# A change to a kernel

A Trainium2 kernel in Tile for eight cores. Each change is traced through the code before it is run; then its result is given, and at the end why.

## The inputs

From the reference program:

~~~python
kernel_name = 'mk_flamingo_gated_d2_seqx_r4_f7f0a2'
~~~

The reference program's inputs, by name, type and shape, before any split over the cores:

~~~text
x: bfloat16 [8, 256, 256]
ctx_1024: bfloat16 [8, 120, 256]
mask_Bx1x1xS2_ff0: bfloat16 [8, 1, 1, 120]
g_xattn: bfloat16 [2]
g_ffn: bfloat16 [2]
L0_xattn_Wq: bfloat16 [256, 256]
L0_xattn_bq: bfloat16 [256]
L0_xattn_Wk: bfloat16 [256, 256]
L0_xattn_bk: bfloat16 [256]
L0_xattn_Wv: bfloat16 [256, 256]
L0_xattn_bv: bfloat16 [256]
L0_xattn_Wo: bfloat16 [256, 256]
L0_xattn_bo: bfloat16 [256]
L0_ffn_router_w: bfloat16 [256, 8]
L0_ffn_w_gate: bfloat16 [8, 256, 688]
L0_ffn_w_up: bfloat16 [8, 256, 688]
L0_ffn_w_down: bfloat16 [8, 688, 256]
L1_xattn_Wq: bfloat16 [256, 256]
L1_xattn_bq: bfloat16 [256]
L1_xattn_Wk: bfloat16 [256, 256]
L1_xattn_bk: bfloat16 [256]
L1_xattn_Wv: bfloat16 [256, 256]
L1_xattn_bv: bfloat16 [256]
L1_xattn_Wo: bfloat16 [256, 256]
L1_xattn_bo: bfloat16 [256]
L1_ffn_router_w: bfloat16 [8, 256]
L1_ffn_w1_all: bfloat16 [8, 256, 256]
L1_ffn_w2_all: bfloat16 [8, 256, 256]
~~~

## The kernel

This version passes the check below.

~~~python
from concourse import bass, mybir
from concourse.libnrt import get_dma_mask_from_physical, logical_to_physical_core_id
from concourse.libnrt import PhysicalAddress
F32 = mybir.dt.float32
BF = mybir.dt.bfloat16
HF = mybir.dt.float16
ACT = mybir.ActivationFunctionType
ALU = mybir.AluOpType
AX = mybir.AxisListType
POOL = mybir.EngineType.Pool
ALL8 = ("core_a", "core_b", "hbm")
P = 128
NK = 120
I0 = 688
HS = 1.0 / 64
PE, DVE, ACTE, POOL_ = "pe", "dve", "act", "pool"
LAT = {"pe": 0.19, "dve": 0.17, "act": 0.16, "pool": 0.17}
class Buf:
    def __init__(self, make=None, ring=None, psum=False, ready=0.0, tile=None):
        self.make, self.ring, self.psum, self.ready, self.tile = make, ring, psum, ready, tile
        self.writer, self.readers, self.users, self.pending = None, [], [], 0
    def __getitem__(self, i):
        if self.tile is None:
            self.tile = self.make()
        return self.tile[i]
class Plan:
    def __init__(self, rings):
        self.ops, self.rings, self.prio = [], rings, 0
    def op(self, eng, dur, fn, r=(), w=()):
        o = dict(eng=eng, dur=dur, fn=fn, prio=(self.prio, len(self.ops)), deps=set(), ready=0.0, new=[], bufs=set())
        for b in r:
            o["ready"] = max(o["ready"], b.ready)
            if b.writer is not None:
                o["deps"].add(b.writer)
            if b.psum:
                o["deps"].update(b.readers)
        for b in w:
            if b.writer is not None:
                o["deps"].add(b.writer)
            elif b.ring and not b.users:
                o["new"].append(b)
            o["deps"].update(b.readers)
        i = len(self.ops)
        for b in r:
            b.readers.append(i)
        for b in w:
            b.writer, b.readers = i, []
        for b in list(r) + list(w):
            if i not in b.users:
                b.users.append(i)
            o["bufs"].add(b)
        o["deps"].discard(i)
        self.ops.append(o)
        return o
    def order(self):
        ops = self.ops
        n = len(ops)
        end = [None] * n
        left = [len(o["deps"]) for o in ops]
        outs = [[] for _ in ops]
        for i, o in enumerate(ops):
            for d in o["deps"]:
                outs[d].append(i)
            for b in o["bufs"]:
                b.pending = len(b.users)
        free = {PE: 0.0, DVE: 0.0, ACTE: 0.0, POOL_: 0.0}
        slots = {k: [0.0] * v for k, v in self.rings.items()}
        rel = {}
        avail = {e: [] for e in free}
        for i, o in enumerate(ops):
            if not left[i]:
                avail[o["eng"]].append(i)
        seq = []
        def ready(i):
            o = ops[i]
            t = o["ready"]
            for d in o["deps"]:
                p = ops[d]
                t = max(t, end[d] + (0.06 if p["eng"] == o["eng"] and p["eng"] != PE else
                                     0.0 if p["eng"] == o["eng"] else LAT[p["eng"]]))
            for b in o["new"]:
                if not slots[b.ring]:
                    return None
                t = max(t, min(slots[b.ring]))
            return t
        while len(seq) < n:
            best = None
            for e, lst in avail.items():
                cand = [(max(t, free[e]), i) for i in lst for t in (ready(i),) if t is not None]
                if not cand:
                    continue
                t0 = min(c[0] for c in cand)
                t, i = min((c for c in cand if c[0] <= t0 + 0.03), key=lambda c: ops[c[1]]["prio"])
                if best is None or t < best[0]:
                    best = (t, i)
            assert best is not None, [(i, o["eng"], o["prio"], [b.ring for b in o["new"]]) for e in avail.values() for i in e for o in (ops[i],)]
            t, i = best
            o = ops[i]
            avail[o["eng"]].remove(i)
            for b in o["new"]:
                slots[b.ring].remove(min(slots[b.ring]))
            end[i] = t + o["dur"]
            o["start"] = t
            free[o["eng"]] = end[i]
            for b in o["bufs"]:
                b.pending -= 1
                rel[b] = max(rel.get(b, 0.0), end[i] + LAT[o["eng"]])
                if b.ring and not b.pending:
                    slots[b.ring].append(rel[b])
            for k in outs[i]:
                left[k] -= 1
                if not left[k]:
                    avail[ops[k]["eng"]].append(k)
            seq.append(i)
        return sorted(seq, key=lambda i: (ops[i]["start"], i))
    def emit(self, warm, windows):
        t = 0.6
        for i in self.order():
            o = self.ops[i]
            if o["eng"] == PE:
                while t < o["start"] - 0.25:
                    if any(a <= t < b for a, b in windows):
                        warm()
                    t += 0.216 if t < 5.2 else 0.135
                t = o["start"] + o["dur"] * (1.9 if t < 5.2 else 1.0)
            o["fn"]()
def input_shard_spec():
    return {
        "x": (ALL8, None, None),
        "ctx_1024": (ALL8, None, None),
        "mask_Bx1x1xS2_ff0": (ALL8, None, None, None),
    }
def kernel(tc, ins, outs):
    nc = tc.nc
    V, S, G, T = nc.vector, nc.scalar, nc.gpsimd, nc.tensor
    out = outs[0]
    with (
        tc.sbuf_pool(name="const", bufs=1) as cp,
        tc.sbuf_pool(name="work", bufs=2) as wp,
        tc.psum_pool(name="attn", bufs=4) as ap,
        tc.psum_pool(name="ffn", bufs=3) as fp,
        tc.psum_pool(name="acc", bufs=1) as dp,
    ):
        rings = {"a": 4, "f": 3, "d": 1}
        plan = Plan(rings)
        op = plan.op
        def psum(pool, shape, dt=F32):
            pl = {"a": ap, "f": fp, "d": dp}[pool]
            return Buf(lambda: pl.tile(shape, dt, tag=pool, name="ps_" + pool), ring=pool, psum=True)
        def work(tag, shape, dt, bufs=2):
            rings[tag] = bufs
            return Buf(lambda: wp.tile(shape, dt, tag=tag, name=tag, bufs=bufs), ring=tag)
        def const(name, shape, dt):
            return Buf(tile=cp.tile(shape, dt, name=name))
        clock = {"t": 1.2, "sync": 0.3, "scalar": 0.3, "gpsimd": 0.9}
        def load(buf, sel, src, eng, n):
            getattr(nc, eng).dma_start(sel, src)
            clock[eng] += 0.57
            clock["t"] = max(clock["t"], clock[eng] + (0.9 if eng != "gpsimd" else 0.6)) + max(n / 340e3, 0.02)
            buf.ready = max(buf.ready, clock["t"] + (0.6 if eng != "gpsimd" else 2.3))
        W = {}
        def load_w(key, name, eng):
            W[key] = const(name, [P, 2, 256], BF)
            load(W[key], W[key][:], ins[name][:, :].rearrange("(c p) n -> p c n", p=P), eng, 131072)
        X = const("X", [P, 2, 256], BF)
        load(X, X[:], ins["x"][:, :, :].rearrange("o (t p) d -> p (o t) d", p=P), "sync", 131072)
        ctx = const("ctx", [NK, 256], BF)
        load(ctx, ctx[:], ins["ctx_1024"][0, :, :], "scalar", 61440)
        load_w("k0", "L0_xattn_Wk", "sync")
        load_w("q0", "L0_xattn_Wq", "scalar")
        mhalf = const("mhalf", [P, 1], F32)
        V.memset(mhalf[:], -0.5)
        S.activation(cp.tile([P, 1], F32, name="tbl")[:], mhalf[:], ACT.Tanh)
        ident = const("ident", [P, P], BF)
        V.memset(ident[:], 0.0)
        G.affine_select(out=ident[:], in_=ident[:], compare_op=ALU.not_equal, fill=1.0, base=0,
                        pattern=[[-1, P]], channel_multiplier=1)
        ident.ready = 1.4
        brow = [const(f"brow{l}", [3, 256], BF) for l in range(2)]
        borow = [const(f"borow{l}", [1, 256], BF) for l in range(2)]
        mB = const("mB", [P, NK], BF)
        gin = const("gin", [P, 4], BF)
        RW0 = const("RW0", [P, 2, 8], BF)
        RW1r = const("RW1r", [8, 256], BF)
        def load_bias(l, i, eng):
            load(brow[l], brow[l][i:i + 1, :], ins[f"L{l}_xattn_b{'qkv'[i]}"][:].unsqueeze(0), eng, 512)
        load_bias(0, 1, "gpsimd")
        load_bias(0, 0, "gpsimd")
        load_bias(0, 2, "gpsimd")
        brow[0].ready = 3.6
        load(mB, mB[:], ins["mask_Bx1x1xS2_ff0"][0, 0, 0, :].partition_broadcast(P), "sync", 61440)
        load_w("v0", "L0_xattn_Wv", "scalar")
        load_w("o0", "L0_xattn_Wo", "sync")
        load(gin, gin[:, 0:2], ins["g_xattn"][:].partition_broadcast(P), "scalar", 20000)
        load(gin, gin[:, 2:4], ins["g_ffn"][:].partition_broadcast(P), "scalar", 20000)
        load(borow[0], borow[0][:], ins["L0_xattn_bo"][:].unsqueeze(0), "sync", 512)
        load(RW0, RW0[:], ins["L0_ffn_router_w"][:, :].rearrange("(c p) e -> p c e", p=P), "sync", 37000)
        WG, WU, WD, WD4, WD5 = [], [], [], [], []
        def load_pair(p):
            e = 2 * p
            for lst, w, n in ((WG, "L0_ffn_w_gate", "WG"), (WU, "L0_ffn_w_up", "WU")):
                t = const(f"{n}{p}", [P, 4, I0], BF)
                load(t, t[:], ins[w][e:e + 2, :, :].rearrange("e (k p) n -> p (e k) n", p=P), "sync", 704512)
                lst.append(t)
            wd = ins["L0_ffn_w_down"]
            d = const(f"WD{p}", [P, 2, 4, 256], BF)
            for i in range(2):
                load(d, d[:, i], wd[e + i, 0:512, :].rearrange("(c p) n -> p c n", p=P), "sync", 262144)
            d4 = const(f"WD4{p}", [112, 2, 256], BF)
            load(d4, d4[:], wd[e:e + 2, 512:624, :].rearrange("e p n -> p e n"), "sync", 114688)
            d5 = const(f"WD5{p}", [P, 256], BF)
            for i in range(2):
                load(d5, d5[64 * i:64 * i + 64, :], wd[e + i, 624:688, :], "sync", 32768)
            WD.append(d)
            WD4.append(d4)
            WD5.append(d5)
        load_pair(0)
        load_pair(1)
        for n, k in (("L1_xattn_Wk", "k1"), ("L1_xattn_Wq", "q1"), ("L1_xattn_Wv", "v1"), ("L1_xattn_Wo", "o1")):
            load_w(k, n, "sync")
        for i in range(3):
            load_bias(1, i, "sync")
        load(borow[1], borow[1][:], ins["L1_xattn_bo"][:].unsqueeze(0), "sync", 512)
        load(RW1r, RW1r[:], ins["L1_ffn_router_w"][:, :], "sync", 4096)
        load_pair(2)
        load_pair(3)
        W1 = const("W1", [P, 8, 2, 256], BF)
        W2 = const("W2", [P, 8, 2, 256], BF)
        for e in range(0, 8, 4):
            for wt, n in ((W1, "L1_ffn_w1_all"), (W2, "L1_ffn_w2_all")):
                load(wt, wt[:, e:e + 4].rearrange("p e k n -> p (e k) n"),
                     ins[n][e:e + 4, :, :].rearrange("e (k p) n -> p (e k) n", p=P), "sync", 524288)
        ones = const("ones", [P, P], BF)
        V.memset(ones[:], 1.0)
        dummy = const("dummy", [P, 256], BF)
        V.memset(dummy[:], 0.0)
        KF, KM, VA, WQ, WO, bcol = [None, None], [None, None], [None, None], [None, None], [None, None], [None, None]
        for l in range(2):
            KM[l] = const(f"KM{l}", [P, 2, 2, NK], BF)
            KF[l] = const(f"KF{l}", [P, 2, 8, P], BF)
            V.memset(KF[l][:], 0.0)
            VA[l] = const(f"VA{l}", [NK, 16, 17], HF)
            V.memset(VA[l][:, :, 16:17], 1.0)
        EV = [cp.tile([P, 7, 256], BF, name=f"EV{t}") for t in range(2)]
        def pe(n, cols):
            return n * (cols * 0.000515 + 0.003)
        def dve(n):
            return 0.067 + n / 960.0
        def dve2(n):
            return 0.067 + n / 1920.0
        def act(n):
            return 0.053 + n / 1200.0
        def pool(n):
            return 0.13 + 0.0019 * n
        def layernorm(x, xb):
            st, mv = work("bnst", [P, 6], F32), work("bnmv", [P, 2], F32)
            ve, rs = work("ve", [P, 1], F32), work("rs", [P, 1], F32)
            xn = work("xn", [P, 256], HF)
            op(DVE, 0.335, lambda: V.bn_stats(st[:], x()), [xb], [st])
            op(DVE, 0.075, lambda: V.bn_aggr(mv[:], st[:]), [st], [mv])
            op(DVE, 0.07, lambda: V.tensor_scalar(ve[:], mv[:, 1:2], 1e-5, None, op0=ALU.add), [mv], [ve])
            op(POOL_, 0.505, lambda: G.tensor_tensor(rs[:], ve[:], mhalf[:], op=ALU.pow), [ve, mhalf], [rs])
            op(DVE, 0.323, lambda: V.tensor_scalar(xn[:], x(), mv[:, 0:1], rs[:], op0=ALU.subtract, op1=ALU.mult),
               [xb, mv, rs], [xn])
            return xn
        def transposed(xn, pl):
            ps = psum(pl, [P, 2, P], HF)
            xt = work("xT", [P, 2, P], HF, 4)
            def f():
                for c in range(2):
                    T.transpose(ps[:, c, :], xn[:, c * P:(c + 1) * P], identh[:])
            op(PE, pe(2, 128), f, [xn, identh], [ps])
            op(DVE, 0.2, lambda: V.tensor_copy(xt[:], ps[:]), [ps], [xt])
            return xt
        def bias_cols(l):
            tp = psum("a", [P, 2, 4], BF)
            bcol[l] = const(f"bcol{l}", [P, 2, 3], F32)
            def f():
                for c in range(2):
                    T.transpose(tp[:, c, 0:3], brow[l][:, c * P:(c + 1) * P], ident[0:3, 0:3])
            op(PE, pe(2, 10), f, [brow[l], ident], [tp])
            op(DVE, 0.07, lambda: V.tensor_copy(bcol[l][:], tp[:, :, 0:3]), [tp], [bcol[l]])
        def kv_setup(l, wk, wv):
            kps = psum("a", [P, 2, NK])
            vps = psum("a", [NK, 256])
            def fk():
                for g in range(2):
                    for c in range(2):
                        T.matmul(kps[:, g, :], lhsT=wk[:, c, g * P:(g + 1) * P], rhs=ctxT[:, c, :],
                                 start=c == 0, stop=c == 1)
            def fv():
                for c in range(2):
                    T.matmul(vps[:], lhsT=ctxT[:, c, :], rhs=wv[:, c, :], start=c == 0, stop=c == 1)
            op(PE, pe(4, NK), fk, [wk, ctxT], [kps])
            bm = const(f"bm{l}", [P, 2, 2], F32)
            op(DVE, 0.07, lambda: V.tensor_tensor(bm[:], bcol[l][:, :, 1:2].to_broadcast([P, 2, 2]),
                                                  pm[:].unsqueeze(1).to_broadcast([P, 2, 2]), op=ALU.mult),
               [bcol[l], pm], [bm])
            for g in range(2):
                for par in range(2):
                    op(ACTE, 0.34, lambda g=g, par=par: S.activation(
                        KM[l][:, g, par, 0:NK], kps[:, g, :], ACT.Identity, bias=bm[:, g, par:par + 1],
                        scale=pm[:, par:par + 1]), [kps, bm, pm], [KM[l]])
            for j in range(4):
                r = slice(32 * j, 32 * j + 32)
                op(POOL_, 0.6, lambda r=r, j=j: G.tensor_copy(KF[l][r, :, 2 * j:2 * j + 2, 0:NK], KM[l][r]),
                   [KM[l]], [KF[l]])
            op(PE, pe(2, 256), fv, [wv, ctxT], [vps])
            op(ACTE, act(256), lambda: S.copy(VA[l][:, :, 0:16], vps[:].rearrange("k (h r) -> k h r", r=16)),
               [vps], [VA[l]])
        def attention(l, x, xb, xt, name, pl):
            qps = psum(pl, [P, 2, P])
            qt = work("QT", [P, 2, P], HF)
            def fq():
                for g in range(2):
                    for c in range(2):
                        T.matmul(qps[:, g, :], lhsT=WQ[l][:, c, g * P:(g + 1) * P], rhs=xt[:, c, :],
                                 start=c == 0, stop=c == 1)
            op(PE, pe(4, 128), fq, [WQ[l], xt], [qps])
            op(DVE, dve(256), lambda: V.tensor_tensor(qt[:], qps[:], bcol[l][:, :, 0:1].to_broadcast([P, 2, P]),
                                                      op=ALU.add), [qps, bcol[l]], [qt])
            nmx, pt = [], []
            sall = [psum(pl, [P, 4, NK]) for j in range(4)]
            def fm(js):
                for j in js:
                    T.matmul(sall[j][:].rearrange("p a k -> p (a k)"), lhsT=ones[32 * j:32 * j + 1, :],
                             rhs=mneg[32 * j:32 * j + 1, :, :].rearrange("p a k -> p (a k)"),
                             start=True, stop=False)
            if l == 0:
                for js in ((0, 1), (2,), (3,)):
                    op(PE, pe(1, 480), lambda js=js: fm(js), [mneg, ones, KM[l], VA[l], xt], [sall[j] for j in js])
            for j in range(4):
                sps = sall[j]
                nm = work(f"nmx{j}", [P, 4], BF)
                def fs(j=j, sps=sps):
                    r = slice(32 * j, 32 * j + 32)
                    for g in range(2):
                        T.matmul(sps[:, 2 * g:2 * g + 2, :], lhsT=qt[r, g, :], rhs=KM[l][r, g, :, 0:NK],
                                 start=l == 1, stop=l == 1 or g == 1)
                op(PE, pe(2, 80), fs, [qt, KM[l]], [sps])
                op(DVE, 0.565, lambda nm=nm, sps=sps: V.tensor_reduce(out=nm[:], in_=sps[:], axis=AX.X, op=ALU.max,
                                                                      negate=True), [sps], [nm])
                nmx.append(nm)
            for j in range(4):
                sps = psum(pl, [P, 4, P])
                def fs(j=j, sps=sps):
                    for a in range(4):
                        T.matmul(sps[:, a, :], lhsT=nmx[j][:, a:a + 1].to_broadcast([P, P]), rhs=ident[:],
                                 start=a == 0, stop=False)
                    for a in range(4):
                        T.matmul(sps[:, a, :], lhsT=KF[l][:, a // 2, 2 * j + a % 2, :], rhs=qt[:, a // 2, :],
                                 start=False, stop=a == 3)
                op(PE, pe(8, 128), fs, [nmx[j], ident, KF[l], qt], [sps])
                p_ = work(f"PT{j}", [NK, 4, P], HF)
                def fe(sps=sps, p_=p_):
                    if l == 0:
                        S.activation(p_[:], sps[0:NK, :, :], ACT.Exp, scale=0.25, bias=mcol[0:NK, :])
                    else:
                        S.activation(p_[:], sps[0:NK, :, :], ACT.Exp, scale=0.25)
                op(ACTE, act(512) + (0.093 if l == 0 else 0), fe, [sps] + ([mcol] if l == 0 else []), [p_])
                pt.append(p_)
            ops = psum(pl, [P, 16, 17])
            for j in range(4):
                def fo(j=j):
                    for a in range(4):
                        h = 8 * (a // 2) + 2 * j + a % 2
                        T.matmul(ops[:, h, :], lhsT=pt[j][:, a, :], rhs=VA[l][:, h, :], start=True, stop=True)
                op(PE, 0.11, fo, [pt[j], VA[l]], [ops])
            rec = work("rec", [P, 16, 1], F32)
            on = work("on", [P, 16, 16], HF)
            op(DVE, 0.17, lambda: V.reciprocal(rec[:], ops[:, :, 16:17]), [ops], [rec])
            op(DVE, dve(256), lambda: V.tensor_tensor(on[:], ops[:, :, 0:16], rec[:].to_broadcast([P, 16, 16]),
                                                      op=ALU.mult), [ops, rec], [on])
            tps = psum(pl, [P, 2, P], HF)
            ot = work("OT", [P, 2, P], HF)
            def ft():
                onf = on[:].rearrange("p h r -> p (h r)")
                for c in range(2):
                    T.transpose(tps[:, c, :], onf[:, c * P:(c + 1) * P], identh[:])
            op(PE, pe(2, 128), ft, [on, identh], [tps])
            op(DVE, dve(256), lambda: V.tensor_tensor(ot[:], tps[:], bcol[l][:, :, 2:3].to_broadcast([P, 2, P]),
                                                      op=ALU.add), [tps, bcol[l]], [ot])
            aps = psum(pl, [P, 256])
            op(PE, pe(1, 256), lambda: T.matmul(aps[:], lhsT=ones[0:1, :], rhs=borow[l][:], start=True, stop=False),
               [ones, borow[l], on], [aps])
            def fa():
                for c in range(2):
                    T.matmul(aps[:], lhsT=ot[:, c, :], rhs=WO[l][:, c, :], start=False, stop=c == 1)
            op(PE, pe(2, 256), fa, [ot, WO[l]], [aps])
            x1 = const(f"x1_{name}", [P, 256], F32)
            op(DVE, 0.4, lambda: V.scalar_tensor_tensor(out=x1[:], in0=aps[:], scalar=tg[:, l:l + 1], in1=x(),
                                                        op0=ALU.mult, op1=ALU.add), [aps, tg, xb], [x1])
            return x1
        def router(l, xt, rw, pl):
            lps = psum(pl, [P, 8])
            mx, nm = work("mx", [P, 8], F32), work("nm", [P, 1], F32)
            e, z = work("e", [P, 8], F32), work("z", [P, 1], F32)
            em, s2 = work("em", [P, 8], F32), work("s2", [P, 1], F32)
            rs, c = work("rr", [P, 1], F32), work("c", [P, 8], HF)
            def fl():
                for k in range(2):
                    T.matmul(lps[:], lhsT=xt[:, k, :], rhs=rw[:, k, :], start=k == 0, stop=k == 1)
            op(PE, 0.06, fl, [xt, rw], [lps])
            op(DVE, 0.073, lambda: V.max(mx[:], lps[:]), [lps], [mx])
            op(DVE, 0.07, lambda: V.tensor_scalar(nm[:], mx[:, 0:1], -1.0, None, op0=ALU.mult), [mx], [nm])
            op(ACTE, 0.2, lambda: S.activation(e[:], lps[:], ACT.Exp, bias=nm[:], accum_out=z[:]),
               [lps, nm], [e, z])
            op(DVE, 0.135, lambda: V.scalar_tensor_tensor(out=em[:], in0=lps[:], scalar=mx[:, 1:2], in1=e[:],
                                                          op0=ALU.is_ge, op1=ALU.mult, accum_out=s2[:]),
               [lps, mx, e], [em, s2])
            if l == 0:
                op(DVE, 0.07, lambda: V.scalar_tensor_tensor(out=s2[:], in0=z[:], scalar=1e-6, in1=s2[:],
                                                             op0=ALU.mult, op1=ALU.add), [z, s2], [s2])
            op(DVE, 0.08, lambda: V.reciprocal(rs[:], s2[:]), [s2], [rs])
            op(DVE, 0.13, lambda: V.tensor_scalar(c[:], em[:], rs[:], None, op0=ALU.mult), [em, rs], [c])
            cB = []
            for q in range(2):
                ps = psum(pl, [P, 4, P])
                t = work(f"cB{q}", [P, 4, P], HF)
                def fb(q=q, ps=ps):
                    for i in range(4):
                        T.matmul(ps[:, i, :], lhsT=c[:, 4 * q + i:4 * q + i + 1].to_broadcast([P, P]), rhs=identh[:],
                                 start=True, stop=True)
                op(PE, pe(4, 128), fb, [c, identh], [ps])
                op(ACTE, act(512), lambda t=t, ps=ps: S.copy(t[:], ps[:]), [ps], [t])
                cB.append(t)
            return cB
        def scaled_x(xt, cB, e):
            xe = work("xe", [P, 2, P], HF, 6)
            t = cB[e // 4]
            op(POOL_, 0.625, lambda: G.tensor_tensor(xe[:], xt[:], t[:, e % 4:e % 4 + 1, :].to_broadcast([P, 2, P]),
                                                     op=ALU.mult), [xt, t], [xe])
            return xe
        GP, UP = [None] * 4, [None] * 4
        def proj_op(ps, i, w, wb, xb):
            def f():
                for k in range(2):
                    T.matmul(ps[:, i, :], lhsT=w(k), rhs=xb[:, k, :], start=k == 0, stop=k == 1)
            op(PE, pe(2, 128), f, [wb, xb], [ps])
        def ffn0(half, xt, cB, x1, dst):
            acc = psum("d", [P, 256])
            first = [True]
            def down(hb, h, wb, w, last=False):
                def f(first=first[0]):
                    T.matmul(acc[:], lhsT=h(), rhs=w, start=first, stop=last)
                first[0] = False
                op(PE, pe(1, 256), f, [hb, wb], [acc])
            for p in range(4):
                wg, wu = WG[p], WU[p]
                if GP[p] is None:
                    for lst, w, n in ((GP, wg, "G"), (UP, wu, "U")):
                        t = const(f"{n}P{p}", [P, 2, 2, 64], BF)
                        op(DVE, 0.135, lambda t=t, w=w: V.tensor_copy(
                            t[:], w[:, :, 624:688].rearrange("p (e k) n -> p k e n", k=2)), [w], [t])
                        lst[p] = t
                hs = []
                late = half == 0 and p == 0
                xes = [xt if late else scaled_x(xt, cB, 2 * p + i) for i in range(2)]
                for i in range(2):
                    gps, ups = psum("f", [P, 4, P]), psum("f", [P, 4, P])
                    for a in range(4):
                        proj_op(gps, a, lambda k, i=i, a=a, wg=wg: wg[:, 2 * i + k, a * P:a * P + P], wg, xt)
                    t, a_ = work("tnh", [P, 4, P], F32), work("sg", [P, 4, P], HF)
                    uc, h = work("uc", [P, 4, P], HF), work(f"h{half}", [P, 4, P], HF, 4)
                    op(ACTE, act(512), lambda t=t, g=gps: S.activation(t[:], g[:], ACT.Tanh, scale=0.5), [gps], [t])
                    op(DVE, dve(512), lambda t=t, g=gps, a_=a_: V.scalar_tensor_tensor(
                        out=a_[:], in0=t[:], scalar=1.0, in1=g[:], op0=ALU.add, op1=ALU.mult), [t, gps], [a_])
                    for a in range(4):
                        proj_op(ups, a, lambda k, i=i, a=a, wu=wu: wu[:, 2 * i + k, a * P:a * P + P], wu, xes[i])
                    op(ACTE, act(512), lambda uc=uc, u=ups: S.activation(uc[:], u[:], ACT.Copy, scale=HS / 2),
                       [ups], [uc])
                    if i == 0:
                        op(POOL_, 1.12, lambda h=h, a_=a_, uc=uc: G.tensor_tensor(h[:], a_[:], uc[:], op=ALU.mult),
                           [a_, uc], [h])
                    else:
                        op(DVE, dve2(512), lambda h=h, a_=a_, uc=uc: V.tensor_tensor(h[:], a_[:], uc[:], op=ALU.mult),
                           [a_, uc], [h])
                    if late:
                        h0, h = h, work(f"h{half}", [P, 4, P], HF, 4)
                        t = cB[0]
                        op(DVE, dve2(512), lambda h=h, h0=h0, t=t, i=i: V.tensor_tensor(
                            h[:], h0[:], t[:, i:i + 1, :].to_broadcast([P, 4, P]), op=ALU.mult), [h0, t], [h])
                    hs.append(h)
                gps, ups = psum("f", [P, 3, P]), psum("f", [P, 3, P])
                for i in range(2):
                    proj_op(gps, i, lambda k, i=i, wg=wg: wg[:, 2 * i + k, 512:640], wg, xt)
                proj_op(gps, 2, lambda k, p=p: GP[p][:, k].rearrange("p e n -> p (e n)"), GP[p], xt)
                for i in range(2):
                    proj_op(ups, i, lambda k, i=i, wu=wu: wu[:, 2 * i + k, 512:640], wu, xes[i])
                proj_op(ups, 2, lambda k, p=p: UP[p][:, k].rearrange("p e n -> p (e n)"), UP[p], xt)
                t, a_ = work("tnh3", [P, 3, P], F32), work("sg3", [P, 3, P], HF)
                uc, w5 = work("uc3", [P, 2, P], HF), work("w5", [P, P], HF)
                h4, h5 = work(f"h4{half}", [P, 2, P], HF), work(f"h5{half}", [P, P], HF)
                op(ACTE, act(384), lambda t=t, g=gps: S.activation(t[:], g[:], ACT.Tanh, scale=0.5), [gps], [t])
                op(DVE, dve(384), lambda t=t, g=gps, a_=a_: V.scalar_tensor_tensor(
                    out=a_[:], in0=t[:], scalar=1.0, in1=g[:], op0=ALU.add, op1=ALU.mult), [t, gps], [a_])
                op(ACTE, act(256), lambda uc=uc, u=ups: S.activation(uc[:], u[:, 0:2, :], ACT.Copy, scale=HS / 2),
                   [ups], [uc])
                def f5(w5=w5, ups=ups, p=p):
                    for i in range(2):
                        r = slice(64 * i, 64 * i + 64)
                        e = 2 * p + i
                        V.scalar_tensor_tensor(out=w5[r], in0=ups[r, 2, :], scalar=HS / 2, in1=cB[e // 4][r, e % 4, :],
                                               op0=ALU.mult, op1=ALU.mult)
                op(DVE, 0.4, f5, [ups, cB[p // 2]], [w5])
                op(DVE, dve2(256), lambda h4=h4, a_=a_, uc=uc: V.tensor_tensor(h4[:], a_[:, 0:2, :], uc[:], op=ALU.mult),
                   [a_, uc], [h4])
                op(DVE, dve2(128), lambda h5=h5, a_=a_, w5=w5: V.tensor_tensor(h5[:], a_[:, 2, :], w5[:], op=ALU.mult),
                   [a_, w5], [h5])
                if late:
                    g4, h4 = h4, work(f"h4{half}", [P, 2, P], HF)
                    op(DVE, dve2(256), lambda h4=h4, g4=g4, t=cB[0]: V.tensor_tensor(
                        h4[:], g4[:], t[:, 0:2, :], op=ALU.mult), [g4, cB[0]], [h4])
                for i in range(2):
                    for k in range(4):
                        down(hs[i], lambda h=hs[i], k=k: h[:, k, :], WD[p], WD[p][:, i, k, :])
                for i in range(2):
                    down(h4, lambda h4=h4, i=i: h4[0:112, i, :], WD4[p], WD4[p][:, i, :])
                down(h5, lambda h5=h5: h5[:], WD5[p], WD5[p][:], last=p == 3)
            op(DVE, 0.4, lambda: V.scalar_tensor_tensor(out=dst[:], in0=acc[:], scalar=tgs[:, 2:3], in1=x1[:],
                                                        op0=ALU.mult, op1=ALU.add), [acc, tgs, x1], [dst])
        def ffn1(half, xt, cB, x3, dst, dstv):
            acc = psum("d", [P, 256])
            for e in range(8):
                ps = psum("f", [P, 2, P])
                r, h0 = work("relu", [P, 2, P], HF, 3), work(f"hq{half}", [P, 2, P], HF, 8)
                h = work(f"hr{half}", [P, 2, P], HF, 4)
                t = cB[e // 4]
                for i in range(2):
                    proj_op(ps, i, lambda k, e=e, i=i: W1[:, e, k, i * P:(i + 1) * P], W1, xt)
                op(ACTE, act(256), lambda r=r, ps=ps: S.activation(r[:], ps[:], ACT.Relu, scale=0.125), [ps], [r])
                op(DVE, dve2(256), lambda r=r, h0=h0: V.tensor_tensor(h0[:], r[:], r[:], op=ALU.mult), [r], [h0])
                op(DVE, dve2(256), lambda h=h, h0=h0, t=t, e=e: V.tensor_tensor(
                    h[:], h0[:], t[:, e % 4:e % 4 + 1, :].to_broadcast([P, 2, P]), op=ALU.mult), [h0, t], [h])
                def f(e=e, h=h):
                    for i in range(2):
                        T.matmul(acc[:], lhsT=h[:, i, :], rhs=W2[:, e, i, :], start=e == 0 and i == 0,
                                 stop=e == 7 and i == 1)
                op(PE, pe(2, 256), f, [h, W2], [acc])
            op(DVE, 0.4, lambda: V.scalar_tensor_tensor(out=dstv(), in0=acc[:], scalar=tgs[:, 3:4], in1=x3[:],
                                                        op0=ALU.mult, op1=ALU.add), [acc, tgs, x3], [dst])
        identh = const("identh", [P, P], HF)
        pm = const("pm", [P, 2], F32)
        mneg = const("mneg", [P, 4, NK], BF)
        mcol = const("mcol", [NK, 1], F32)
        tg, tgs = const("tg", [P, 4], F32), const("tgs", [P, 4], F32)
        ctxT = const("ctxT", [P, 2, NK], BF)
        WQ[0], WO[0] = W["q0"], W["o0"]
        plan.prio = 1
        op(DVE, 0.1, lambda: V.tensor_copy(identh[:], ident[:]), [ident], [identh])
        op(DVE, 0.2, lambda: V.tensor_reduce(out=pm[:], in_=ident[:].rearrange("p (j t r) -> p t j r", t=2, r=16),
                                             axis=AX.XY, op=ALU.add), [ident], [pm])
        plan.prio = 0
        xn0 = layernorm(lambda: X[:, 0, :], X)
        plan.prio = 1
        tp = psum("a", [P, 2, NK], BF)
        def fct():
            for c in range(2):
                T.transpose(tp[:, c, :], ctx[:, c * P:(c + 1) * P], ident[0:NK, 0:NK])
        op(PE, pe(2, NK), fct, [ctx, ident], [tp])
        op(DVE, 0.19, lambda: V.tensor_copy(ctxT[:], tp[:]), [tp], [ctxT])
        bias_cols(0)
        op(DVE, 0.2, lambda: V.tensor_scalar(mneg[:], mB[:].unsqueeze(1).to_broadcast([P, 4, NK]), -4.0e9, None,
                                             op0=ALU.mult), [mB], [mneg])
        kv_setup(0, W["k0"], W["v0"])
        mps = psum("f", [NK, 1])
        op(PE, 0.03, lambda: T.matmul(mps[:], lhsT=mneg[0:1, 0, :], rhs=ones[0:1, 0:1], start=True, stop=True),
           [mneg, ones], [mps])
        op(DVE, 0.07, lambda: V.tensor_scalar(mcol[:], mps[:], 0.25, None, op0=ALU.mult), [mps], [mcol])
        op(ACTE, 0.1, lambda: S.activation(tg[:], gin[:], ACT.Tanh), [gin], [tg])
        op(DVE, 0.07, lambda: V.tensor_scalar(tgs[:], tg[:], 1.0 / HS, None, op0=ALU.mult), [tg], [tgs])
        plan.prio = 9
        for t in range(2):
            op(POOL_, 1.53, lambda t=t: G.memset(EV[t][:], 0.0), [Buf(ready=9.0 + 2 * t)], [])
        x1, x2, x3, xT1, cBs = [None] * 2, [None] * 2, [None] * 2, [None] * 2, [None] * 2
        for t in range(2):
            plan.prio = 0 if t == 0 else 2
            pl = "f" if t else "a"
            xn = layernorm(lambda: X[:, 1, :], X) if t else xn0
            x1[t] = attention(0, lambda t=t: X[:, t, :], X, transposed(xn, pl), f"0{t}", pl)
            xT1[t] = transposed(layernorm(lambda t=t: x1[t][:], x1[t]), pl)
            cBs[t] = router(0, xT1[t], RW0, pl)
        def setup1():
            bias_cols(1)
            def wtrans(key, eng):
                src = W[key]
                dst = const("wT" + key, [P, 2, 256], BF)
                ps = psum("a", [P, 2, 2, P], BF)
                def f():
                    for c in range(2):
                        for r in range(2):
                            T.transpose(ps[:, c, r, :], src[:, r, c * P:(c + 1) * P], ident[:])
                op(PE, pe(4, 128), f, [src, ident], [ps])
                if eng == DVE:
                    op(DVE, 0.33, lambda: V.tensor_copy(dst[:], ps[:].rearrange("p c r n -> p c (r n)")), [ps], [dst])
                else:
                    op(ACTE, act(512), lambda: S.copy(dst[:], ps[:].rearrange("p c r n -> p c (r n)")), [ps], [dst])
                return dst
            wk = wtrans("k1", DVE)
            wv = wtrans("v1", ACTE)
            kv_setup(1, wk, wv)
            WQ[1] = wtrans("q1", ACTE)
            WO[1] = wtrans("o1", DVE)
            rw = const("RW1", [P, 2, 8], BF)
            ps = psum("a", [P, 2, 8], BF)
            def f():
                for c in range(2):
                    T.transpose(ps[:, c, :], RW1r[:, c * P:(c + 1) * P], ident[0:8, 0:8])
            op(PE, 0.06, f, [RW1r, ident], [ps])
            op(DVE, 0.07, lambda: V.tensor_copy(rw[:], ps[:]), [ps], [rw])
            return rw
        OUT = cp.tile([P, 2, 256], BF, name="OUT")
        OB = [Buf(), Buf()]
        f1 = [None, None]
        for t in range(2):
            x2[t] = const(f"x2_{t}", [P, 256], F32)
        plan.prio = 4
        ffn0(0, xT1[0], cBs[0], x1[0], x2[0])
        plan.prio = 3
        RW1 = setup1()
        for t in range(2):
            if t == 1:
                plan.prio = 6
                ffn0(1, xT1[1], cBs[1], x1[1], x2[1])
            plan.prio = 3 + 2 * t
            xt = transposed(layernorm(lambda t=t: x2[t][:], x2[t]), "a")
            x3[t] = attention(1, lambda t=t: x2[t][:], x2[t], xt, f"1{t}", "a")
            xt = transposed(layernorm(lambda t=t: x3[t][:], x3[t]), "a")
            f1[t] = xt, router(1, xt, RW1, "a")
        for t in range(2):
            plan.prio = 7 + t
            ffn1(t, *f1[t], x3[t], OB[t], lambda t=t: OUT[:, t, :])
        E = mybir.EngineType
        with tc.manual_schedule(engines={E.PE, E.DVE, E.Activation, E.Pool}):
            wps = psum("d", [P, 256])
            plan.emit(lambda: T.matmul(wps[:], lhsT=dummy[:, 0:P], rhs=dummy[:], start=True, stop=True), [(0, 25)])
        ov = out[:, :, :].rearrange("b (t p) d -> p b t d", p=P)
        with tc.collective(replica_groups=[list(range(8))], shared_outs=[EV[0][:], EV[1][:]], sems=2) as cc:
            for t in range(2):
                nc.sync.dma_start(ov[:, 0, t, :], OUT[:, t, :])
                for arm in tc.SwitchCoreId([POOL], n=128):
                    me = arm.logical % 8
                    base = arm.logical - me
                    def phys(r):
                        return logical_to_physical_core_id(base + r, arm.node_id_4)
                    if me:
                        pa = PhysicalAddress.from_phys(phys(0), node_id=arm.node_id_4)
                        cc.remote_dma(EV[t][:, me - 1, :], OUT[:, t, :], remote_sem=cc.sems[t], pid=pa.pnc,
                                      routing_id=pa.rid,
                                      dma_engine_mask=get_dma_mask_from_physical(arm.pa.phys, phys(0)))
                    else:
                        n = sum(bin(get_dma_mask_from_physical(phys(r), phys(0))).count("1") for r in range(1, 8))
                        if t == 0:
                            cc.wait_entry_barrier(synchronizes=[EV[0][:], EV[1][:]])
                        cc.wait_inc(cc.sems[t], n, acquire=[EV[t][:]])
                nc.sync.dma_start(ov[:, 1:8, t, :], EV[t][:])
~~~

## The check

Each version is built for the chip and then run in the instruction-level simulator with its race detector on. The run must end, and the outputs must be finite and agree with the reference within bounds. A version can fail by a data race, a semaphore race, a deadlock, NaN or inf, wrong values, a read of memory that it has not written, or a refusal by the build. The simulator fills memory that was never written with NaN and refuses most reads of bytes that still belong to an earlier tile. Tile gives a tile its slot at its first write; tiles of one tag take their slots in the order in which the code first writes them, while other ready work may be reordered; a deadlock over slots is found when the kernel is built.

## Change 1, to the kernel above

~~~diff
--- before.py
+++ after.py
@@ -633,7 +633,7 @@
         E = mybir.EngineType
         with tc.manual_schedule(engines={E.PE, E.DVE, E.Activation, E.Pool}):
             wps = psum("d", [P, 256])
-            plan.emit(lambda: T.matmul(wps[:], lhsT=dummy[:, 0:P], rhs=dummy[:], start=True, stop=True), [(0, 25)])
+            plan.emit(lambda: T.matmul(wps[:], lhsT=dummy[:, 0:P], rhs=dummy[:], start=True, stop=True), [(0, 25), (70, 200)])
         ov = out[:, :, :].rearrange("b (t p) d -> p b t d", p=P)
         with tc.collective(replica_groups=[list(range(8))], shared_outs=[EV[0][:], EV[1][:]], sems=2) as cc:
             for t in range(2):
~~~

### Trace

1. One hunk. In the `plan.emit` call the list `[(0, 25)]` becomes `[(0, 25), (70, 200)]`. It touches when `warm()` is issued on the PE: a 256-column matmul into `wps`, a PSUM tile of tag "d" from `dp`, whose pool says `bufs=1`. No operand, shape or semaphore line changes.

2. Operand legality. Each warm matmul is `T.matmul(wps[:], lhsT=dummy[:, 0:P], rhs=dummy[:], start=True, stop=True)`: bf16 operands from SBUF, 256 fp32 columns (1024 bytes), within one 2 KiB bank. `dummy` is written by `V.memset(dummy[:], 0.0)` before the plan. Nothing illegal or unwritten here.

3. Who else uses tag "d". `psum("d", ...)` makes a `Buf` with a lazy `pl.tile(shape, dt, tag=pool, ...)`. `acc = psum("d", [P, 256])` appears in `ffn0` (called twice) and `ffn1` (called twice). With `wps` that makes five tiles on one slot. The planner models `"d": 1` for the four accumulators only; `wps` is in no `op`, so `order()` gives it no slot life.

4. First trips of `emit`. `t = 0.6`. X is ready near 2.8 by the load clock, so PE operations start some microseconds in; the `while` loop meets `0 <= t < 25` and calls `warm()`. `wps` is created and first written here, before any accumulator, and takes the only "d" slot. Later warms reuse the same Python tile, since `Buf.__getitem__` keeps `self.tile`.

5. Middle trip. The first `down` of `ffn0(0)` writes the first `acc`. That tile needs the slot of `wps`, so it waits for the release of `wps`, which follows every access of `wps`. In the passing version no warm is issued at t >= 25, and its build shows that all its warms precede this first write.

6. Question: does the plan reach t >= 70 with a PE gap above 0.25? Sum the modelled PE work. `pe(2, 128)` is 0.138 and `pe(1, 256)` is 0.135. Each p of `ffn0` has 22 projections (3.03) and 11 downs (1.48), so 4.5; times 4 and 2 halves gives 36. `ffn1` is 8 × 0.545 = 4.4 per half, 8.7 in all. Four attentions are about 4 each, 16 to 17; routers, transposes and setup add about 5. Total: about 67.

7. Starting point. The first gate projection needs `xT1[0]`. K load, KM activations, four Pool copies of 0.6 into KF, four exps, the output chain and a second layernorm with its 0.505 Pool `pow` put that near 16. At most about 11 of the 67 can run before. So even a gapless PE ends near 72.

8. Tail gaps. After the last `down` of `ffn0(1)` comes a serial chain: `dst` 0.4, layernorm about 1.7, transpose and copy, q, four reductions of 0.565, four exps of 0.48, reciprocal, product, transpose, output, layernorm, router (max, exp, `s2`, reciprocal, `cB` copies), then `ffn1(1)`. That is roughly 18 to 20, while the PE has only the attention's own 4, `ffn1(0)` at 4.4 and the final 4.4 to fill it. The end lies near 80, with gaps around the layernorm and the router longer than 0.25 and at t above 70. `any(a <= t < b ...)` is true there, so `warm()` runs.

9. Last trip by hand. PE issue order becomes: warms on `wps`; `acc` of `ffn0(0)`; `acc` of `ffn0(1)`; `ffn1` accumulators around more warms on `wps`. `tc.manual_schedule` names E.PE, so that order stands. The first `acc` write needs the slot released by `wps`; that release needs the late warm; the late warm sits behind the `acc` write on the same in-order PE stream. With E.PE in `tc.manual_schedule`, the late warm cannot overtake. The cycle is closed.

10. Alternative: could the late warm overwrite a live accumulator or read stale bytes instead? That would need the slot passed on while `wps` still has an accessor to come; release depends on all accessors, so the block at the first `acc` comes first. No collision is reached.

11. Weighing. Space, operands and the collective code are unchanged. The slot cycle holds on every schedule once one warm is issued past 70, which the estimate supports with some margin. The forecast is a deadlock over the single "d" slot, found at build time.

Verdict before the run: it deadlocks (chance of passing: 6 in 100).

### Result

The version deadlocked.

~~~text
concourse.bass_interp.DeadlockException: Deadlock detected!
Tile ps_d_757 (needed by I-758, InstMatmult from kernel.py::445) is waiting for a slot of tag 'd' of pool 'acc' (bufs=1); all of that tag's slots are held by ps_d_266.
If the tiles on a line above must be live at the same time, raise bufs= for their tag or give some of them another tag.
Core 0, ins I-759, InstMatmult from kernel.py::445 deadlocked waiting for instruction I-758, InstMatmult from kernel.py::445 to start in instruction I-759
Core 0, ins I-762, InstMatmult from kernel.py::445 deadlocked waiting for instruction I-759, InstMatmult from kernel.py::445 to start in instruction I-762
Core 0, ins I-769, InstMatmult from kernel.py::438 deadlocked waiting for instruction I-763, InstMatmult from kernel.py::445 to start in instruction I-769
Core 0, ins I-770, InstMatmult from kernel.py::438 deadlocked waiting for instruction I-769, InstMatmult from kernel.py::438 to start in instruction I-770
Core 0, ins I-772, InstMatmult from kernel.py::438 deadlocked waiting for instruction I-770, InstMatmult from kernel.py::438 to start in instruction I-772
Core 0, ins I-778, InstMatmult from kernel.py::438 deadlocked waiting for instruction I-773, InstMatmult from kernels/tile_own_e
~~~

## Why change 1 failed

Another version passed the same check. Against the failing version (the hunks that bear on the fault; 6 others are left out):

~~~diff
--- before.py
+++ after.py
@@ -41,6 +41,7 @@
                 o["new"].append(b)
             o["deps"].update(b.readers)
         i = len(self.ops)
+        o["i"] = i
         for b in r:
             b.readers.append(i)
         for b in w:
@@ -115,15 +116,25 @@
         return sorted(seq, key=lambda i: (ops[i]["start"], i))
     def emit(self, warm, windows):
         t = 0.6
+        make, windows = windows
+        tile, on = None, windows[0][0] is None
+        windows = list(windows)
         for i in self.order():
             o = self.ops[i]
             if o["eng"] == PE:
+                if windows and i == windows[0][1]["i"]:
+                    on, tile = False, None
+                    windows.pop(0)
                 while t < o["start"] - 0.25:
-                    if any(a <= t < b for a, b in windows):
-                        warm()
+                    if on:
+                        if tile is None:
+                            tile = make()
+                        warm(tile)
                     t += 0.216 if t < 5.2 else 0.135
                 t = o["start"] + o["dur"] * (1.9 if t < 5.2 else 1.0)
             o["fn"]()
+            if windows and windows[0][0] is not None and i == windows[0][0]["i"]:
+                on = True
 def input_shard_spec():
     return {
         "x": (ALL8, None, None),
@@ -143,6 +154,7 @@
     ):
         rings = {"a": 4, "f": 3, "d": 1}
         plan = Plan(rings)
+        marks = {"f0": [], "f1": []}
         op = plan.op
         def psum(pool, shape, dt=F32):
             pl = {"a": ap, "f": fp, "d": dp}[pool]
@@ -444,7 +465,8 @@
                 def f(first=first[0]):
                     T.matmul(acc[:], lhsT=h(), rhs=w, start=first, stop=last)
                 first[0] = False
-                op(PE, pe(1, 256), f, [hb, wb], [acc])
+                o = op(PE, pe(1, 256), f, [hb, wb], [acc])
+                marks["f0"].append(o)
             for p in range(4):
                 wg, wu = WG[p], WU[p]
                 if GP[p] is None:
@@ -536,9 +558,12 @@
                     for i in range(2):
                         T.matmul(acc[:], lhsT=h[:, i, :], rhs=W2[:, e, i, :], start=e == 0 and i == 0,
                                  stop=e == 7 and i == 1)
-                op(PE, pe(2, 256), f, [h, W2], [acc])
-            op(DVE, 0.4, lambda: V.scalar_tensor_tensor(out=dstv(), in0=acc[:], scalar=tgs[:, 3:4], in1=x3[:],
+                o = op(PE, pe(2, 256), f, [h, W2], [acc])
+                if e == 0:
+                    marks["f1"].append(o)
+            o = op(DVE, 0.4, lambda: V.scalar_tensor_tensor(out=dstv(), in0=acc[:], scalar=tgs[:, 3:4], in1=x3[:],
                                                         op0=ALU.mult, op1=ALU.add), [acc, tgs, x3], [dst])
+            marks["f1"].append(o)
         identh = const("identh", [P, P], HF)
         pm = const("pm", [P, 2], F32)
         mneg = const("mneg", [P, 4, NK], BF)
@@ -632,8 +658,8 @@
             ffn1(t, *f1[t], x3[t], OB[t], lambda t=t: OUT[:, t, :])
         E = mybir.EngineType
         with tc.manual_schedule(engines={E.PE, E.DVE, E.Activation, E.Pool}):
-            wps = psum("d", [P, 256])
-            plan.emit(lambda: T.matmul(wps[:], lhsT=dummy[:, 0:P], rhs=dummy[:], start=True, stop=True), [(0, 25), (70, 200)])
+            plan.emit(lambda t: T.matmul(t[:], lhsT=dummy[:, 0:P], rhs=dummy[:], start=True, stop=True),
+                      (lambda: psum("d", [P, 256]), [(None, marks["f0"][0]), (marks["f1"][1], marks["f1"][2])]))
         ov = out[:, :, :].rearrange("b (t p) d -> p b t d", p=P)
         with tc.collective(replica_groups=[list(range(8))], shared_outs=[EV[0][:], EV[1][:]], sems=2) as cc:
             for t in range(2):
~~~

`wps = psum("d", [P, 256])` makes its tile once, at the first `warm()`, and `Buf.__getitem__` keeps it, so each later warm writes the same tile. Pool `acc` has `bufs=1`, and `order()` never sees `wps`, because no `op` names it.

With `(70, 200)`, a PE gap of more than 0.25 after planned time 70 issues a warm behind `ffn0`'s matmuls. The first `acc` write then needs the slot of `wps`. That slot is released only after the last warm, and that warm stands later in the same manually ordered PE stream. The two wait on each other.

The message fits: `ps_d_757`, needed by I-758 at `T.matmul(acc[:], lhsT=h(), rhs=w, start=first, stop=last)`, waits while `ps_d_266` holds the slot. The message does not name the line that made the holder, but the code settles it: the warms begin at `t = 0.6`, before the first planned matmul, so `wps` takes the only slot of tag "d" first and keeps it until the late warm. The deciding rule comes from the message and Tile's slot handling: a tile keeps its slot until its last access.

`(0, 25)` protected the passing kernel: its last warm precedes the first `acc` write.

The repair ends the first window at `marks["f0"][0]`, sets `tile = None`, and calls `make()` for a new tile only between `marks["f1"][1]` and `marks["f1"][2]`, after one accumulator is read and before the next is written. That cures the cycle.

On a chip. The build stops while the instructions are being ordered, so no program exists and nothing reaches a chip.

The trace in hindsight. The cause reached is the real one. Step 9 decided it, on the slot release found in step 5. Step 6 is false in "routers, transposes and setup add about 5": four routers 2.45, eight transposes 1.10 and setup 2.41 give about 6, so the PE total is about 67.6. Step 8 is false in "the PE has only the attention's own 4, `ffn1(0)` at 4.4 and the final 4.4": layer 1's `router` adds 0.61 and two transposes 0.28. Neither changes the finding. The start "near 16" in step 7 and the chain of "18 to 20" in step 8 are estimates, not sums. The result settles the doubt they carried: at least one warm fell past 70. No second fault was named.

To carry over. When filler writes to one cached PSUM tile are extended in time, check whether another tile of the same one-slot tag is first written between the filler's first and last access.
